# A change to a kernel

A Trainium2 kernel in Tile for eight cores. Each change is traced through the code before it is run; then its result is given, and at the end why.

## The inputs

From the reference program:

~~~python
kernel_name = 'mk_conv_seq_d2_conv_nchw512_956cf8'
~~~

The reference program's inputs, by name, type and shape, before any split over the cores:

~~~text
x: bfloat16 [8, 512, 32, 32]
L0_conv_Wq: bfloat16 [512, 512]
L0_conv_bq: bfloat16 [512]
L0_conv_Wk: bfloat16 [512, 512]
L0_conv_bk: bfloat16 [512]
L0_conv_Wv: bfloat16 [512, 512]
L0_conv_bv: bfloat16 [512]
L0_conv_Wo: bfloat16 [512, 512]
L0_conv_bo: bfloat16 [512]
L0_conv_gamma: bfloat16 [512]
L0_conv_beta: bfloat16 [512]
L1_conv_gamma: bfloat16 [512]
L1_conv_beta: bfloat16 [512]
L1_conv_wq: bfloat16 [512, 512]
L1_conv_bq: bfloat16 [512]
L1_conv_wk: bfloat16 [512, 512]
L1_conv_bk: bfloat16 [512]
L1_conv_wv: bfloat16 [512, 512]
L1_conv_bv: bfloat16 [512]
L1_conv_wp: bfloat16 [512, 512]
L1_conv_bp: bfloat16 [512]
~~~

## The kernel

This version passes the check below.

~~~python
from concourse import bass, mybir
from concourse.kernels.custom_comms.mesh import tile_mesh_allgather_device
from concourse.masks import make_identity
from concourse.replica_groups import get_dma_mask_from_physical, logical_to_physical_core_id
BF = mybir.dt.bfloat16
F32 = mybir.dt.float32
AF = mybir.ActivationFunctionType
ALU = mybir.AluOpType
ENG = mybir.EngineType
AX = mybir.AxisListType
P = 128
C = 512
N = 1024
CC = 4
NH = 8
HD = 64
EPS = 1e-5
SAFE = 64.0
GS = 2
GROUPS = [list(range(8))]
BLOCKS = [(0, 256), (256, 256), (512, 256), (768, 256)]
PIECES = [(0, 0, 4), (1, 0, 4), (2, 0, 2), (2, 2, 4), (3, 0, 1), (3, 1, 2), (3, 2, 3), (3, 3, 4)]
def input_shard_spec():
    return {"x": (("core_a", "core_b", "hbm"), None, None, None)}
def kernel(tc, ins, outs):
    nc = tc.nc
    out_v = outs[0].rearrange("r (a p) h w -> p (r a) (h w)", p=P)
    out_r = outs[0].rearrange("r (a p) h w -> p r a (h w)", p=P)
    x_v = ins["x"][0].rearrange("(a p) h w -> p a (h w)", p=P)
    def nat(name):
        return ins[name].rearrange("(a p) c -> p a c", p=P)
    with (
        tc.sbuf_pool(name="keep", bufs=1) as keep,
        tc.sbuf_pool(name="small", bufs=4) as small,
        tc.psum_pool(name="pss", bufs=3) as pss,
        tc.psum_pool(name="psm", bufs=2) as psm,
        tc.manual_schedule(engines={ENG.PE, ENG.Activation}),
    ):
        def s_tile():
            return pss.tile([P, 2, 512], F32, name="s")
        def m_tile(shape, dt=F32):
            return psm.tile(shape, dt, name="m", tag="m")
        xs = keep.tile([P, CC, N], BF, name="xs")
        qT = [keep.tile([P, N], BF, name=f"qT{p}") for p in range(4)]
        kT = [keep.tile([P, N], BF, name=f"kT{p}") for p in range(4)]
        V = keep.tile([P, 8, NH, HD + 1], BF, name="V")
        WoT = keep.tile([P, CC, C], BF, name="WoT")
        MT = keep.tile([P, CC, C], BF, name="MT")
        WpT = keep.tile([P, CC, C], BF, name="WpT")
        x1 = keep.tile([P, CC, N], BF, name="x1")
        cols = keep.tile([P, 40], F32, name="cols")
        colsb = keep.tile([P, 40], BF, name="colsb")
        idn = keep.tile([P, P], BF, name="idn")
        onesc = keep.tile([P, P], BF, name="onesc")
        ones = keep.tile([P, P], BF, name="ones")
        gmat = keep.tile([P, P], F32, name="gmat")
        nhalf = keep.tile([P, CC], F32, name="nhalf")
        hmat = keep.tile([P, P], F32, name="hmat")
        onesf = keep.tile([P, P], F32, name="onesf")
        idnf = keep.tile([P, P], F32, name="idnf")
        okc = keep.tile([P, 4], F32, name="okc")
        bq2 = keep.tile([P, CC], F32, name="bq2")
        bv2 = keep.tile([P, CC], F32, name="bv2")
        bv2b = keep.tile([P, CC], BF, name="bv2b")
        bo2 = keep.tile([P, CC], F32, name="bo2")
        u1 = keep.tile([P, CC], F32, name="u1")
        bp2 = keep.tile([P, CC], F32, name="bp2")
        A1 = keep.tile([P, CC], F32, name="A1")
        B1 = keep.tile([P, CC], F32, name="B1")
        VEC = ["L0_conv_gamma", "L0_conv_beta", "L0_conv_bq", "L0_conv_bv", "L0_conv_bo", "L1_conv_gamma", "L1_conv_beta", "L1_conv_bq", "L1_conv_bv", "L1_conv_bp"]
        ix = {n: i * 4 for i, n in enumerate(VEC)}
        def col(name, a):
            return cols[:, ix[name] + a: ix[name] + a + 1]
        def colb(name, a):
            return colsb[:, ix[name] + a: ix[name] + a + 1]
        def gn_affine(pool, gps):
            gam = cols[:, ix["L1_conv_gamma"]:ix["L1_conv_gamma"] + 4].unsqueeze(2)
            bet = cols[:, ix["L1_conv_beta"]:ix["L1_conv_beta"] + 4].unsqueeze(2)
            gs = pool.tile([P, CC, 2], F32, name="gs")
            nc.vector.tensor_copy(gs[:], gps[:])
            gv = pool.tile([P, CC, 1], F32, name="gv")
            m3 = pool.tile([P, CC, 1], F32, name="m3")
            nc.vector.tensor_tensor(m3[:], gs[:, :, 0:1], gs[:, :, 0:1], ALU.mult)
            nc.vector.scalar_tensor_tensor(gv[:], gs[:, :, 1:2], EPS, m3[:], op0=ALU.add, op1=ALU.subtract)
            nc.gpsimd.tensor_tensor(gv[:], gv[:], nhalf[:].unsqueeze(2), ALU.pow)
            nc.vector.scalar_tensor_tensor(m3[:], gs[:, :, 0:1], -1.0, gam, op0=ALU.mult, op1=ALU.mult)
            nc.vector.tensor_tensor(A1[:].unsqueeze(2), gv[:], gam, ALU.mult)
            nc.vector.tensor_tensor(m3[:], m3[:], gv[:], ALU.mult)
            nc.vector.tensor_tensor(B1[:].unsqueeze(2), m3[:], bet, ALU.add)
        with tc.sbuf_pool(name="l0", bufs=1) as l0, tc.sbuf_pool(name="ptp", bufs=4) as ptp:
            WqT = l0.tile([P, CC, C], BF, name="WqT")
            WkT = l0.tile([P, CC, C], BF, name="WkT")
            WvT = l0.tile([P, CC, C], BF, name="WvT")
            wv1 = l0.tile([P, CC, C], BF, name="wv1")
            wp1T = l0.tile([P, CC, C], BF, name="wp1T")
            wq1 = l0.tile([P, CC, C], BF, name="wq1")
            wk1 = l0.tile([P, CC, C], BF, name="wk1")
            xn = l0.tile([P, CC, N], BF, name="xn")
            o_sb = [l0.tile([P, 8, P], BF, name=f"o{p}") for p in range(4)]
            oT = [l0.tile([P, N], BF, name=f"oT{p}") for p in range(4)]
            vta = l0.tile([12, P], BF, name="vta")
            vtb = l0.tile([28, P], BF, name="vtb")
            def vec_load(i):
                t, j = (vta, i) if i < 3 else (vtb, i - 3)
                nc.sync.dma_start(out=t[4 * j:4 * j + 4, :], in_=ins[VEC[i]].rearrange("(a p) -> a p", p=P))
            for c in range(CC):
                nc.sync.dma_start(out=xs[:, c, :], in_=x_v[:, c, :])
            for i in range(3):
                vec_load(i)
            nc.sync.dma_start(out=wq1[:], in_=nat("L1_conv_wq"))
            nc.sync.dma_start(out=wk1[:], in_=nat("L1_conv_wk"))
            nc.sync.dma_start_transpose(out=WqT[:], in_=ins["L0_conv_Wq"][:, :])
            nc.sync.dma_start_transpose(out=WkT[:], in_=ins["L0_conv_Wk"][:, :])
            nc.sync.dma_start_transpose(out=WvT[:], in_=ins["L0_conv_Wv"][:, :])
            for i in range(3, len(VEC)):
                vec_load(i)
            nc.sync.dma_start_transpose(out=WoT[:], in_=ins["L0_conv_Wo"][:, :])
            nc.sync.dma_start_transpose(out=wp1T[:], in_=ins["L1_conv_wp"][:, :])
            nc.sync.dma_start(out=wv1[:], in_=nat("L1_conv_wv"))
            nc.vector.memset(onesc[:], 1.0 / C)
            warm = l0.tile([P, 512], BF, name="warm")
            nc.vector.memset(warm[:], 0.0)
            nc.vector.memset(ones[:], 1.0)
            nc.vector.memset(nhalf[:], -0.5)
            epst = l0.tile([P, 1], F32, name="epst")
            nc.vector.memset(epst[:], EPS)
            lnw = l0.tile([P, 1], F32, name="lnw")
            nc.scalar.activation(lnw[:], epst[:], AF.Ln)
            def warm_pe(k):
                w = s_tile()
                for i in range(k):
                    nc.tensor.matmul(w[:, i % 2, :], onesc[:], warm[:], start=True, stop=True)
            make_identity(nc, idn[:])
            nc.vector.memset(gmat[:], 1.0 / 16)
            g3 = gmat[:].rearrange("p (g i) -> p g i", i=16)
            nc.gpsimd.affine_select(out=g3, in_=g3, compare_op=ALU.is_ge, fill=0.0, base=0,
                                    pattern=[[-16, 8], [0, 16]], channel_multiplier=1)
            nc.gpsimd.affine_select(out=g3, in_=g3, compare_op=ALU.is_ge, fill=0.0, base=15,
                                    pattern=[[16, 8], [0, 16]], channel_multiplier=-1)
            nc.vector.memset(hmat[:], 0.0)
            nc.vector.memset(onesf[:], 1.0)
            nc.gpsimd.tensor_copy(idnf[:], idn[:])
            for j in range(2):
                nc.vector.memset(hmat[j * HD:(j + 1) * HD, j * HD:(j + 1) * HD], HD ** -0.5)
            nc.vector.memset(V[:, :, :, HD:HD + 1], 1.0)
            sq = l0.tile([P, CC, N], BF, name="sq")
            warm_pe(6)
            mean_ps, ex2_ps = s_tile(), s_tile()
            for c in range(CC):
                nc.vector.tensor_tensor(sq[:, c, :], xs[:, c, :], xs[:, c, :], ALU.mult)
            def stat_mm(ps, src, c):
                for h in range(2):
                    nc.tensor.matmul(ps[:, h, :], onesc[:], src[:, c, h * 512:(h + 1) * 512],
                                     start=(c == 0), stop=(c == CC - 1))
            for ps, src, c in ((mean_ps, xs, 0), (ex2_ps, sq, 0), (mean_ps, xs, 1), (mean_ps, xs, 2), (ex2_ps, sq, 1),
                               (mean_ps, xs, 3), (ex2_ps, sq, 2), (ex2_ps, sq, 3)):
                stat_mm(ps, src, c)
            def vec_cols(t, o, n):
                m = m_tile([P, n], BF)
                nc.tensor.transpose(m[:], t[:], idn[0:n, 0:n])
                nc.vector.tensor_copy(cols[:, o:o + n], m[:])
                nc.vector.tensor_copy(colsb[:, o:o + n], m[:])
            vec_cols(vta, 0, 12)
            warm_pe(6)
            mean = l0.tile([P, N], BF, name="mean")
            msq = l0.tile([P, 2, 512], F32, name="msq")
            var = [l0.tile([P, 512], F32, name=f"var{h}") for h in range(2)]
            rstd = [l0.tile([P, 512], BF, name=f"rstd{h}") for h in range(2)]
            for h in range(2):
                nc.scalar.activation(msq[:, h, :], mean_ps[:, h, :], AF.Square)
            for h in range(2):
                nc.scalar.copy(mean[:, h * 512:(h + 1) * 512], mean_ps[:, h, :])
            for h in range(2):
                nc.vector.scalar_tensor_tensor(var[h][:], ex2_ps[:, h, :], 0.0, msq[:, h, :],
                                               op0=ALU.max, op1=ALU.subtract)
                nc.vector.tensor_scalar(var[h][:], var[h][:], 0.0, None, op0=ALU.max)
            for h in range(2):
                nc.scalar.activation(var[h][:], var[h][:], AF.Ln, bias=epst[:])
            for h in range(2):
                nc.scalar.activation(rstd[h][:], var[h][:], AF.Exp, scale=-0.5)
            for h in range(2):
                sl = slice(h * 512, (h + 1) * 512)
                for c in range(CC):
                    (nc.vector, nc.gpsimd)[h].tensor_tensor(xn[:, c, sl], xs[:, c, sl], mean[:, sl], ALU.subtract)
                    nc.vector.tensor_scalar(xn[:, c, sl], xn[:, c, sl], col("L0_conv_gamma", c), None, op0=ALU.mult)
                for c in range(CC):
                    nc.vector.tensor_tensor(xn[:, c, sl], xn[:, c, sl], rstd[h][:], ALU.mult)
            gm = {}
            kS = sq
            def qk_quantum(p, which, h):
                w, dst = ((WqT, qT), (WkT, kT))[which]
                m = m_tile([P, 512])
                for c in range(CC):
                    nc.tensor.matmul(m[:], w[:, c, p * P:(p + 1) * P], xn[:, c, h * 512:(h + 1) * 512],
                                     start=(c == 0), stop=(c == CC - 1))
                if p == 0 and which == 0:
                    nc.scalar.activation(dst[p][:, h * 512:(h + 1) * 512], m[:], AF.Identity, bias=bq2[:, p:p + 1])
                elif p == 0:
                    nc.scalar.copy(dst[p][:, h * 512:(h + 1) * 512], m[:])
                elif which == 0:
                    nc.vector.tensor_scalar(dst[p][:, h * 512:(h + 1) * 512], m[:], bq2[:, p:p + 1], None, op0=ALU.add)
                else:
                    nc.vector.tensor_copy(dst[p][:, h * 512:(h + 1) * 512], m[:])
                if h == 0:
                    gm[p, which] = small.tile([P, 2], F32, name=f"gm{which}")
                nc.vector.tensor_reduce(gm[p, which][:, h:h + 1], dst[p][:, h * 512:(h + 1) * 512], axis=AX.X,
                                        op=ALU.max, apply_absolute_value=True)
            def guard(p):
                gq, gk = gm[p, 0], gm[p, 1]
                mq = small.tile([P, 1], F32, name="mq")
                nc.vector.tensor_tensor(mq[:], gq[:, 0:1], gq[:, 1:2], ALU.max)
                prod = small.tile([P, 1], F32, name="prod")
                nc.vector.tensor_scalar(prod[:], gk[:, 0:1], gk[:, 1:2], mq[:], op0=ALU.max, op1=ALU.mult)
                m = m_tile([P, 1])
                nc.tensor.matmul(m[:], hmat[:], prod[:], start=True, stop=True)
                nc.vector.tensor_scalar(okc[:, p:p + 1], m[:], SAFE, None, op0=ALU.is_le)
                for h in range(2):
                    nc.vector.tensor_scalar(kS[:, p, h * 512:(h + 1) * 512], kT[p][:, h * 512:(h + 1) * 512],
                                            okc[:, p:p + 1], None, op0=ALU.mult)
            def v_quantum(nt):
                m = m_tile([P, 512])
                for c in range(CC):
                    nc.tensor.matmul(m[:], xn[:, c, nt * P:(nt + 1) * P], WvT[:, c, :],
                                     start=(c == 0), stop=(c == CC - 1))
                nc.vector.tensor_copy(V[:, nt, :, 0:HD], m[:].rearrange("p (h d) -> p h d", d=HD))
            PT = {}
            def s_unit_mm(p, h, kt):
                s = s_tile()
                for j in range(2):
                    nc.tensor.matmul(s[:, j, :], kS[j * HD:(j + 1) * HD, p, kt * P:(kt + 1) * P],
                                     qT[p][j * HD:(j + 1) * HD, h * 512:(h + 1) * 512], start=True, stop=True)
                return s
            def s_unit_exp(s, p, h, kt):
                if (p, h) not in PT:
                    PT[p, h] = ptp.tile([P, 8, 2, 512], BF, name="PT")
                nc.scalar.activation(PT[p, h][:, kt, :, :], s[:], AF.Exp, scale=HD ** -0.5)
            def pv_quantum(p, h, j):
                m = m_tile([P, 4, HD + 1])
                for qt in range(4):
                    for kt in range(8):
                        nc.tensor.matmul(m[:, qt, :], PT[p, h][:, kt, j, qt * P:(qt + 1) * P],
                                         V[:, kt, 2 * p + j, :], start=(kt == 0), stop=(kt == 7))
                rd = small.tile([P, 4, 1], F32, name="rd")
                nc.vector.reciprocal(rd[:], m[:, :, HD:HD + 1])
                nc.vector.tensor_tensor(o_sb[p][:, h * 4:(h + 1) * 4, j * HD:(j + 1) * HD], m[:, :, 0:HD],
                                        rd[:].to_broadcast([P, 4, HD]), ALU.mult)
            def t_quantum(p, h):
                m = m_tile([P, 4, P], BF)
                for qt in range(4):
                    nc.tensor.transpose(m[:, qt, :], o_sb[p][:, h * 4 + qt, :], idn[:])
                nc.vector.tensor_copy(oT[p][:, h * 512:(h + 1) * 512], m[:].rearrange("p a b -> p (a b)"))
            def fold2(dst, lhs, rhs, c0):
                m = s_tile()
                for i in range(2):
                    c = c0 + i
                    for a in range(CC):
                        nc.tensor.matmul(m[:, i, :], lhs[:, a, c * P:(c + 1) * P], rhs[:, a, :],
                                         start=(a == 0), stop=(a == CC - 1))
                nc.scalar.copy(dst[:, c0:c0 + 2, :], m[:])
            def bias_fold(dst, w, vec, add):
                m = m_tile([P, CC])
                for oc in range(CC):
                    for a in range(CC):
                        nc.tensor.matmul(m[:, oc:oc + 1], w[:, a, oc * P:(oc + 1) * P],
                                         vec[:, a:a + 1] if isinstance(vec, bass.AP) else colb(vec, a),
                                         start=(a == 0), stop=(a == CC - 1))
                if add is None:
                    nc.vector.tensor_copy(dst[:], m[:])
                else:
                    nc.vector.tensor_tensor(dst[:], m[:], cols[:, ix[add]:ix[add] + 4], ALU.add)
            def qk_fill(p):
                return [lambda p=p, w=w, h=h: qk_quantum(p, w, h) for h in range(2) for w in range(2)]
            def v_fill(lo, hi):
                return [lambda nt=nt: v_quantum(nt) for nt in range(lo, hi)]
            def pv_fill(p, h):
                return [lambda p=p, h=h, j=j: pv_quantum(p, h, j) for j in range(2)]
            def t_fill(p, h):
                return [lambda p=p, h=h: t_quantum(p, h)]
            fold2(MT, wq1, wk1, 0)
            bias_fold(bq2, WqT, "L0_conv_beta", "L0_conv_bq")
            qk_quantum(0, 0, 0)
            qk_quantum(0, 1, 0)
            v_quantum(0)
            qk_quantum(0, 1, 1)
            qk_quantum(0, 0, 1)
            for nt in range(1, 4):
                v_quantum(nt)
            guard(0)
            v_quantum(4)
            fills = []
            def at(pos, f):
                fills.append((pos, f))
            def gd(p):
                return lambda: guard(p)
            f = qk_fill(1)
            v = v_fill(5, 8)
            c = pv_fill(0, 0)
            for pos, q in ((2, v[0]), (4, f[0]), (4, f[1]), (6, f[2]), (8, f[3]), (8, v[1]), (10, v[2]), (12, c[0]),
                           (12, gd(1)), (14, c[1]), (16, lambda: vec_cols(vtb, 12, 28))):
                at(pos, q)
            for p in (1, 2):
                f, b_, c = qk_fill(p + 1), pv_fill(p - 1, 1), pv_fill(p, 0)
                for pos, q in ((2, t_fill(p - 1, 0)[0]), (2, f[0]), (4, b_[0]), (4, f[1]), (6, f[2]), (8, f[3]), (8, b_[1]),
                               (10, c[0]), (12, t_fill(p - 1, 1)[0]), (12, gd(p + 1)), (14 if p == 1 else 18, c[1])):
                    at(16 * p + pos, q)
            bfold = [lambda: (bias_fold(bv2, WvT, "L0_conv_beta", "L0_conv_bv"),
                              nc.vector.tensor_copy(bv2b[:], bv2[:])),
                     lambda: bias_fold(bo2, WoT, bv2b[:], "L0_conv_bo")]
            wo0 = [lambda oc=oc: wo_quantum(oc, 0) for oc in range(CC)]
            b_, c = pv_fill(2, 1), pv_fill(3, 0)
            for pos, q in ((52, b_[0]), (52, t_fill(2, 0)[0]), (54, b_[1]), (56, bfold[0]), (56, t_fill(2, 1)[0]),
                           (58, c[0]), (58, bfold[1]), (60, c[1]), (62, t_fill(3, 0)[0]), (62, wo0[0]),
                           (64, wo0[1]), (64, wo0[2]), (64, wo0[3])):
                at(pos, q)
            stats = l0.tile([P, CC, 2, 6], F32, name="stats")
            def wo_quantum(oc, h):
                m = m_tile([P, 512])
                for p in range(4):
                    nc.tensor.matmul(m[:], WoT[:, p, oc * P:(oc + 1) * P], oT[p][:, h * 512:(h + 1) * 512],
                                     start=(p == 0), stop=(p == 3))
                sl = slice(h * 512, (h + 1) * 512)
                nc.vector.scalar_tensor_tensor(x1[:, oc, sl], m[:], bo2[:, oc:oc + 1], xs[:, oc, sl],
                                               op0=ALU.add, op1=ALU.add)
                nc.vector.bn_stats(stats[:, oc, h, :], x1[:, oc, sl])
            units = [(p, h, kt) for p in range(4) for h in range(2) for kt in range(8)]
            done = 0
            for g in range(0, 64, GS):
                grp = units[g:g + GS]
                ss = [s_unit_mm(*u) for u in grp]
                for sg, u in zip(ss, grp):
                    s_unit_exp(sg, *u)
                while done < len(fills) and fills[done][0] <= min(g + GS, 64):
                    fills[done][1]()
                    done += 1
            assert done == len(fills)
            for j in range(2):
                pv_quantum(3, 1, j)
            fold2(MT, wq1, wk1, 2)
            t_quantum(3, 1)
            for oc in range(CC):
                wo_quantum(oc, 1)
            mv = l0.tile([P, CC, 2], F32, name="mv")
            for oc in range(CC):
                nc.vector.bn_aggr(mv[:, oc, :], stats[:, oc, :, :])
            m2 = l0.tile([P, CC, 1], F32, name="m2")
            nc.vector.tensor_tensor(m2[:], mv[:, :, 0:1], mv[:, :, 0:1], ALU.mult)
            nc.vector.tensor_tensor(mv[:, :, 1:2], mv[:, :, 1:2], m2[:], ALU.add)
            fold2(WpT, wv1, wp1T, 0)
            gps = m_tile([P, CC, 2])
            nc.tensor.matmul(gps[:].rearrange("p a b -> p (a b)"), gmat[:], mv[:].rearrange("p a b -> p (a b)"),
                             start=True, stop=True)
            fold2(WpT, wv1, wp1T, 2)
            bias_fold(u1, wk1, "L1_conv_bq", None)
            bias_fold(bp2, wp1T, "L1_conv_bv", "L1_conv_bp")
            gn_affine(l0, gps)
        with (
            tc.sbuf_pool(name="l1", bufs=1, reuse_waits="tile") as l1,
            tc.sbuf_pool(name="l1b", bufs=2, reuse_waits="tile") as l1b,
        ):
            h1 = [l1.tile([P, N], BF, name=f"h1_{c}") for c in range(CC)]
            q1 = [l1.tile([P, N], BF, name=f"q1_{c}") for c in range(CC)]
            v1 = l1.tile([P, 8, C], BF, name="v1")
            sc1 = l1.tile([P, 1], F32, name="sc1")
            sq1 = l1.tile([P, 2, CC, N], BF, name="sq1")
            xr = l1.tile([P, CC, N], BF, name="xr")
            P1 = [l1.tile([P, 8, nb], BF, name=f"P1_{b}") for b, (n0, nb) in enumerate(BLOCKS)]
            ob = [l1.tile([P, hi - lo, BLOCKS[b][1]], BF, name=f"ob_{i}") for i, (b, lo, hi) in enumerate(PIECES)]
            gath = [l1.tile([P, 7, hi - lo, BLOCKS[b][1]], BF, name=f"ga_{i}") for i, (b, lo, hi) in enumerate(PIECES)]
            def make_h1():
                for h in range(2):
                    sl = slice(h * 512, (h + 1) * 512)
                    for c in range(CC):
                        if c % 2 == 0:
                            nc.vector.tensor_scalar(h1[c][:, sl], x1[:, c, sl], A1[:, c:c + 1], B1[:, c:c + 1],
                                                    op0=ALU.mult, op1=ALU.add)
                        else:
                            nc.scalar.activation(h1[c][:, sl], x1[:, c, sl], AF.Identity,
                                                 scale=A1[:, c:c + 1], bias=B1[:, c:c + 1])
            make_h1()
            def q1_quantum(oc, h):
                m = m_tile([P, 512])
                for c in range(CC):
                    nc.tensor.matmul(m[:], MT[:, c, oc * P:(oc + 1) * P], h1[c][:, h * 512:(h + 1) * 512],
                                     start=(c == 0), stop=(c == CC - 1))
                nc.vector.tensor_scalar(q1[oc][:, h * 512:(h + 1) * 512], m[:], u1[:, oc:oc + 1], None, op0=ALU.add)
            def v1_quantum(nt):
                m = m_tile([P, 512])
                for c in range(CC):
                    nc.tensor.matmul(m[:], h1[c][:, nt * P:(nt + 1) * P], WpT[:, c, :],
                                     start=(c == 0), stop=(c == CC - 1))
                nc.scalar.copy(v1[:, nt, :], m[:])
            def make_q1():
                for h in range(2):
                    for oc in range(CC):
                        q1_quantum(oc, h)
                for c in range(CC):
                    nc.vector.tensor_scalar(xr[:, c, :], x1[:, c, :], bp2[:, c:c + 1], None, op0=ALU.add)
            make_q1()
            def s1_unit(b, u):
                n0, nb = BLOCKS[b]
                per = 512 // nb
                s = s_tile()
                for i in range(2 * per):
                    mt = u * 2 * per + i
                    for c in range(CC):
                        nc.tensor.matmul(s[:, i // per, (i % per) * nb:(i % per + 1) * nb],
                                         h1[c][:, mt * P:(mt + 1) * P], q1[c][:, n0:n0 + nb],
                                         start=(c == 0), stop=(c == CC - 1))
                nc.scalar.activation(
                    P1[b][:, u * 2 * per:(u + 1) * 2 * per, :].rearrange("p a n -> p (a n)"),
                    s[:].rearrange("p a n -> p (a n)"), AF.Exp, scale=sc1[:])
            rds = {}
            def den1(b):
                n0, nb = BLOCKS[b]
                d = m_tile([P, nb])
                if b < nblk - 1:
                    t4 = l1b.tile([P, 4, nb], BF, name="t4")
                    nc.vector.tensor_tensor(t4[:], P1[b][:, 0:4, :], P1[b][:, 4:8, :], ALU.add)
                    t2 = l1b.tile([P, 2, nb], BF, name="t2")
                    nc.vector.tensor_tensor(t2[:], t4[:, 0:2, :], t4[:, 2:4, :], ALU.add)
                    t1 = l1b.tile([P, 1, nb], BF, name="t1")
                    nc.vector.tensor_tensor(t1[:], t2[:, 0:1, :], t2[:, 1:2, :], ALU.add)
                    nc.tensor.matmul(d[:], ones[:], t1[:, 0, :], start=True, stop=True)
                else:
                    for mt in range(8):
                        nc.tensor.matmul(d[:], ones[:], P1[b][:, mt, :], start=(mt == 0), stop=(mt == 7))
                rds[b] = l1b.tile([P, nb], F32, name="rden")
                nc.vector.reciprocal(rds[b][:], d[:])
            def pv1(b, oc, npo):
                n0, nb = BLOCKS[b]
                m = m_tile([P, npo, nb])
                for i in range(npo):
                    for mt in range(8):
                        nc.tensor.matmul(m[:, i, :], v1[:, mt, (oc + i) * P:(oc + i + 1) * P], P1[b][:, mt, :],
                                         start=(mt == 0), stop=(mt == 7))
                t = l1b.tile([P, npo, nb], BF, name="t")
                nc.vector.tensor_tensor(t[:], m[:], rds[b][:].unsqueeze(1).to_broadcast([P, npo, nb]), ALU.mult)
                i, lo = next((i, lo) for i, (pb, lo, hi) in enumerate(PIECES) if pb == b and lo <= oc < hi)
                nc.vector.tensor_tensor(ob[i][:, oc - lo:oc - lo + npo, :], t[:], xr[:, oc:oc + npo, n0:n0 + nb], ALU.add)
            nblk = len(BLOCKS)
            nu = [8 * nb // 1024 for _, nb in BLOCKS]
            for i, src in enumerate((h1, q1)):
                for c in range(CC):
                    nc.scalar.activation(sq1[:, i, c, :], src[c][:], AF.Square)
            for nt in range(4):
                v1_quantum(nt)
            nrm = m_tile([P, 2, 8])
            for i in range(2):
                for nt in range(8):
                    for c in range(CC):
                        nc.tensor.matmul(nrm[:, i, nt:nt + 1], sq1[:, i, c, nt * P:(nt + 1) * P], ones[:, 0:1],
                                         start=(c == 0), stop=(c == CC - 1))
            nmax = l1.tile([P, 2], F32, name="nmax")
            nc.vector.tensor_reduce(nmax[:], nrm[:], axis=AX.X, op=ALU.max)
            gmax = l1.tile([1, 2], F32, name="gmax")
            v1_quantum(4)
            ntr = m_tile([1, 2, P])
            for i in range(2):
                nc.tensor.transpose(ntr[:, i, :], nmax[:, i:i + 1], idnf[:])
            okps = m_tile([1, 4])
            nc.tensor.matmul(okps[:], onesf[:, 0:1], okc[:], start=True, stop=True)
            nc.vector.tensor_reduce(gmax[:], ntr[:], axis=AX.X, op=ALU.max)
            okall = l1.tile([1, 5], F32, name="okall")
            nc.vector.tensor_scalar(gmax[:], gmax[:], 1e15, None, op0=ALU.min)
            nc.vector.tensor_scalar(gmax[:, 0:1], gmax[:, 0:1], gmax[:, 1:2], None, op0=ALU.mult)
            nc.vector.tensor_scalar(okall[:, 4:5], gmax[:, 0:1], SAFE * SAFE * C, None, op0=ALU.is_le)
            for nt in range(5, 7):
                v1_quantum(nt)
            okb = m_tile([P, 1])
            nc.tensor.matmul(okb[:], onesf[0:1, :], okall[:, 4:5], start=True, stop=True)
            nc.vector.tensor_scalar(sc1[:], okb[:], C ** -0.5, None, op0=ALU.mult)
            v1_quantum(7)
            nc.vector.tensor_scalar(okall[:, 0:4], okps[:], P - 0.5, None, op0=ALU.is_ge)
            okm = l1.tile([1, 1], F32, name="okm")
            nc.vector.tensor_reduce(okm[:], okall[:], axis=AX.X, op=ALU.min)
            okr = l1.tile([1, 8, 1], F32, name="okr")
            tile_mesh_allgather_device(tc, okr[:], okm[:], "R p f -> S p R f", replica_groups=GROUPS)
            nc.vector.tensor_reduce(okm[:], okr[:].rearrange("p r f -> p (r f)"), axis=AX.X, op=ALU.min)
            oki = l1.tile([1, 1], mybir.dt.int32, name="oki")
            nc.vector.tensor_copy(oki[:], okm[:])
            all_safe = nc.values_load(oki[0:1, 0:1], min_val=0, max_val=1)
            s1_unit(0, 0)
            s1_unit(0, 1)
            for b in range(nblk):
                if b + 1 < nblk:
                    s1_unit(b + 1, 0)
                    den1(b)
                    pv1(b, 0, 2)
                    s1_unit(b + 1, 1)
                    pv1(b, 2, 2)
                else:
                    den1(b)
                    for oc in range(CC):
                        pv1(b, oc, 1)
            with tc.collective(replica_groups=GROUPS, shared_outs=[g[:] for g in gath], sems=len(PIECES)) as cc:
                for arm in tc.SwitchCoreId([ENG.Pool, ENG.SP], n=128):
                    rank = arm.logical % 8
                    base = arm.logical - rank
                    if rank == 0:
                        cc.wait_entry_barrier(synchronizes=[g[:] for g in gath])
                        inc = sum(bin(get_dma_mask_from_physical(logical_to_physical_core_id(base + r), arm.pa.phys)).count("1")
                                  for r in range(1, 8))
                        for i, (b, lo, hi) in enumerate(PIECES):
                            n0, nb = BLOCKS[b]
                            cc.wait_inc(cc.sems[i], inc, acquire=[gath[i][:]])
                            nc.sync.dma_start(out=out_v[:, lo:hi, n0:n0 + nb], in_=ob[i][:])
                            if hi - lo == CC:
                                nc.sync.dma_start(out=out_v[:, 4:32, n0:n0 + nb],
                                                  in_=gath[i][:].rearrange("p r a n -> p (r a) n"))
                            else:
                                for a in range(lo, hi):
                                    nc.sync.dma_start(out=out_r[:, 1:8, a, n0:n0 + nb], in_=gath[i][:, :, a - lo, :])
                    else:
                        dst = logical_to_physical_core_id(base)
                        mask = get_dma_mask_from_physical(arm.pa.phys, dst)
                        for i in range(len(PIECES)):
                            cc.remote_dma(gath[i][:, rank - 1, :, :], ob[i][:], remote_sem=cc.sems[i],
                                          pid=dst % 8, routing_id=arm.pa.rid, dma_engine_mask=mask)
            with tc.If(all_safe == 0):
                with tc.sbuf_pool(name="slow", bufs=2) as sl2:
                    o2 = sq1[:, 0, :, :].rearrange("p a (t d) -> p a t d", d=P)
                    every = sq1[:, 1, :, :].rearrange("p a n -> p (a n)").rearrange("p (r f) -> p r f", r=8)
                    def softmax_T(s, scale):
                        mx = sl2.tile([P, 1], F32, name="mx")
                        nc.vector.tensor_reduce(mx[:], s[:].rearrange("p a n -> p (a n)"), axis=AX.X, op=ALU.max)
                        nc.vector.tensor_scalar(mx[:], mx[:], -scale, None, op0=ALU.mult)
                        e = sl2.tile([P, N], BF, name="e")
                        nc.scalar.activation(e[:], s[:].rearrange("p a n -> p (a n)"), AF.Exp, scale=scale, bias=mx[:])
                        m = m_tile([P, 8, P], BF)
                        for kt in range(8):
                            nc.tensor.transpose(m[:, kt, :], e[:, kt * P:(kt + 1) * P], idn[:])
                        pt = sl2.tile([P, 8, P], BF, name="pt")
                        nc.vector.tensor_copy(pt[:], m[:])
                        return pt
                    for p in range(4):
                        for j in range(2):
                            for qt in range(8):
                                s = s_tile()
                                for h in range(2):
                                    nc.tensor.matmul(s[:, h, :], qT[p][j * HD:(j + 1) * HD, qt * P:(qt + 1) * P],
                                                     kT[p][j * HD:(j + 1) * HD, h * 512:(h + 1) * 512],
                                                     start=True, stop=True)
                                pt = softmax_T(s, HD ** -0.5)
                                m = m_tile([P, HD + 1])
                                for kt in range(8):
                                    nc.tensor.matmul(m[:], pt[:, kt, :], V[:, kt, 2 * p + j, :],
                                                     start=(kt == 0), stop=(kt == 7))
                                rd = sl2.tile([P, 1], F32, name="srd")
                                nc.vector.reciprocal(rd[:], m[:, HD:HD + 1])
                                nc.vector.tensor_scalar(o2[:, p, qt, j * HD:(j + 1) * HD], m[:, 0:HD], rd[:], None,
                                                        op0=ALU.mult)
                    for p in range(4):
                        m = m_tile([P, 8, P], BF)
                        for qt in range(8):
                            nc.tensor.transpose(m[:, qt, :], o2[:, p, qt, :], idn[:])
                        nc.vector.tensor_copy(q1[p][:], m[:].rearrange("p a b -> p (a b)"))
                    st2 = sl2.tile([P, CC, 2, 6], F32, name="st2")
                    mv2 = sl2.tile([P, CC, 2], F32, name="mv2")
                    for oc in range(CC):
                        for h in range(2):
                            sl = slice(h * 512, (h + 1) * 512)
                            m = m_tile([P, 512])
                            for p in range(4):
                                nc.tensor.matmul(m[:], WoT[:, p, oc * P:(oc + 1) * P], q1[p][:, sl],
                                                 start=(p == 0), stop=(p == 3))
                            nc.vector.scalar_tensor_tensor(x1[:, oc, sl], m[:], bo2[:, oc:oc + 1], xs[:, oc, sl],
                                                           op0=ALU.add, op1=ALU.add)
                            nc.vector.bn_stats(st2[:, oc, h, :], x1[:, oc, sl])
                        nc.vector.bn_aggr(mv2[:, oc, :], st2[:, oc, :, :])
                    m4 = sl2.tile([P, CC, 1], F32, name="m4")
                    nc.vector.tensor_tensor(m4[:], mv2[:, :, 0:1], mv2[:, :, 0:1], ALU.mult)
                    nc.vector.tensor_tensor(mv2[:, :, 1:2], mv2[:, :, 1:2], m4[:], ALU.add)
                    gps2 = m_tile([P, CC, 2])
                    nc.tensor.matmul(gps2[:].rearrange("p a b -> p (a b)"), gmat[:],
                                     mv2[:].rearrange("p a b -> p (a b)"), start=True, stop=True)
                    gn_affine(sl2, gps2)
                    make_h1()
                    make_q1()
                    for nt in range(8):
                        v1_quantum(nt)
                    for qt in range(8):
                        qs = slice(qt * P, (qt + 1) * P)
                        s = s_tile()
                        for h in range(2):
                            for c in range(CC):
                                nc.tensor.matmul(s[:, h, :], q1[c][:, qs], h1[c][:, h * 512:(h + 1) * 512],
                                                 start=(c == 0), stop=(c == CC - 1))
                        pt = softmax_T(s, C ** -0.5)
                        d = m_tile([P, P])
                        for mt in range(8):
                            nc.tensor.matmul(d[:], ones[:], pt[:, mt, :], start=(mt == 0), stop=(mt == 7))
                        rd = sl2.tile([P, P], F32, name="srd1")
                        nc.vector.reciprocal(rd[:], d[:])
                        for oc in range(CC):
                            m = m_tile([P, P])
                            for mt in range(8):
                                nc.tensor.matmul(m[:], v1[:, mt, oc * P:(oc + 1) * P], pt[:, mt, :],
                                                 start=(mt == 0), stop=(mt == 7))
                            t = sl2.tile([P, P], BF, name="st")
                            nc.vector.tensor_tensor(t[:], m[:], rd[:], ALU.mult)
                            nc.vector.tensor_tensor(xr[:, oc, qs], t[:], xr[:, oc, qs], ALU.add)
                    for q8 in range(8):
                        qs = slice(q8 * P, (q8 + 1) * P)
                        mine = sl2.tile([P, 512], BF, name="mine")
                        nc.vector.tensor_copy(mine[:].rearrange("p (a n) -> p a n", a=CC), xr[:, :, qs])
                        tile_mesh_allgather_device(tc, every, mine[:], "R p f -> S p R f", replica_groups=GROUPS)
                        nc.sync.dma_start(out=out_v[:, :, qs], in_=every.rearrange("p r (a n) -> p (r a) n", a=CC))
~~~

## The check

Each version is built for the chip and then run in the instruction-level simulator with its race detector on. The run must end, and the outputs must be finite and agree with the reference within bounds. A version can fail by a data race, a semaphore race, a deadlock, NaN or inf, wrong values, a read of memory that it has not written, or a refusal by the build. The simulator fills memory that was never written with NaN and refuses most reads of bytes that still belong to an earlier tile. Tile gives a tile its slot at its first write; tiles of one tag take their slots in the order in which the code first writes them, while other ready work may be reordered; a deadlock over slots is found when the kernel is built. The race detector takes semaphore waits and drains, with what follows from them, as order. Queue order serves between TensorE's matmuls and transposes, except in the row-tile case below; on another engine it does not order a compute instruction's write after an earlier compute instruction's read, whatever the distance. It also counts as data races, when nothing orders them, two engines on one PSUM bank and 32-partition quadrant, reads included; two matmuls from different row tiles of one tiling mode into one bank and quadrant; and two Pool instructions in which different Q7 cores both read or both write the same 16 partitions, the cores being counted from each operand's start partition. A wait on an engine's compute instruction covers its earlier compute instructions. Most reads of SBUF or PSUM bytes last written under another tensor's name are refused, padding included.

## Change 1, to the kernel above

~~~diff
--- before.py
+++ after.py
@@ -1,3 +1,4 @@
+from contextlib import ExitStack
 from concourse import bass, mybir
 from concourse.kernels.custom_comms.mesh import tile_mesh_allgather_device
 from concourse.masks import make_identity
@@ -107,7 +108,7 @@
                 nc.sync.dma_start(out=xs[:, c, :], in_=x_v[:, c, :])
             for i in range(3):
                 vec_load(i)
-            nc.sync.dma_start(out=wq1[:], in_=nat("L1_conv_wq"))
+            nc.sync.dma_start(out=wq1[:, :, 0:256], in_=nat("L1_conv_wq")[:, :, 0:256])
             nc.sync.dma_start(out=wk1[:], in_=nat("L1_conv_wk"))
             nc.sync.dma_start_transpose(out=WqT[:], in_=ins["L0_conv_Wq"][:, :])
             nc.sync.dma_start_transpose(out=WkT[:], in_=ins["L0_conv_Wk"][:, :])
@@ -117,6 +118,7 @@
             nc.sync.dma_start_transpose(out=WoT[:], in_=ins["L0_conv_Wo"][:, :])
             nc.sync.dma_start_transpose(out=wp1T[:], in_=ins["L1_conv_wp"][:, :])
             nc.sync.dma_start(out=wv1[:], in_=nat("L1_conv_wv"))
+            nc.sync.dma_start(out=wq1[:, :, 256:512], in_=nat("L1_conv_wq")[:, :, 256:512])
             nc.vector.memset(onesc[:], 1.0 / C)
             warm = l0.tile([P, 512], BF, name="warm")
             nc.vector.memset(warm[:], 0.0)
@@ -178,13 +180,14 @@
                 nc.scalar.activation(var[h][:], var[h][:], AF.Ln, bias=epst[:])
             for h in range(2):
                 nc.scalar.activation(rstd[h][:], var[h][:], AF.Exp, scale=-0.5)
-            for h in range(2):
+            def normalise(h):
                 sl = slice(h * 512, (h + 1) * 512)
                 for c in range(CC):
                     (nc.vector, nc.gpsimd)[h].tensor_tensor(xn[:, c, sl], xs[:, c, sl], mean[:, sl], ALU.subtract)
                     nc.vector.tensor_scalar(xn[:, c, sl], xn[:, c, sl], col("L0_conv_gamma", c), None, op0=ALU.mult)
                 for c in range(CC):
                     nc.vector.tensor_tensor(xn[:, c, sl], xn[:, c, sl], rstd[h][:], ALU.mult)
+            normalise(0)
             gm = {}
             kS = sq
             def qk_quantum(p, which, h):
@@ -222,7 +225,8 @@
                 for c in range(CC):
                     nc.tensor.matmul(m[:], xn[:, c, nt * P:(nt + 1) * P], WvT[:, c, :],
                                      start=(c == 0), stop=(c == CC - 1))
-                nc.vector.tensor_copy(V[:, nt, :, 0:HD], m[:].rearrange("p (h d) -> p h d", d=HD))
+                (nc.scalar.copy if nt < 5 else nc.vector.tensor_copy)(V[:, nt, :, 0:HD],
+                                                                      m[:].rearrange("p (h d) -> p h d", d=HD))
             PT = {}
             def s_unit_mm(p, h, kt):
                 s = s_tile()
@@ -278,6 +282,7 @@
                 return [lambda p=p, h=h: t_quantum(p, h)]
             fold2(MT, wq1, wk1, 0)
             bias_fold(bq2, WqT, "L0_conv_beta", "L0_conv_bq")
+            normalise(1)
             qk_quantum(0, 0, 0)
             qk_quantum(0, 1, 0)
             v_quantum(0)
@@ -292,25 +297,24 @@
                 fills.append((pos, f))
             def gd(p):
                 return lambda: guard(p)
-            f = qk_fill(1)
-            v = v_fill(5, 8)
-            c = pv_fill(0, 0)
-            for pos, q in ((2, v[0]), (4, f[0]), (4, f[1]), (6, f[2]), (8, f[3]), (8, v[1]), (10, v[2]), (12, c[0]),
-                           (12, gd(1)), (14, c[1]), (16, lambda: vec_cols(vtb, 12, 28))):
-                at(pos, q)
-            for p in (1, 2):
-                f, b_, c = qk_fill(p + 1), pv_fill(p - 1, 1), pv_fill(p, 0)
-                for pos, q in ((2, t_fill(p - 1, 0)[0]), (2, f[0]), (4, b_[0]), (4, f[1]), (6, f[2]), (8, f[3]), (8, b_[1]),
-                               (10, c[0]), (12, t_fill(p - 1, 1)[0]), (12, gd(p + 1)), (14 if p == 1 else 18, c[1])):
-                    at(16 * p + pos, q)
             bfold = [lambda: (bias_fold(bv2, WvT, "L0_conv_beta", "L0_conv_bv"),
                               nc.vector.tensor_copy(bv2b[:], bv2[:])),
                      lambda: bias_fold(bo2, WoT, bv2b[:], "L0_conv_bo")]
             wo0 = [lambda oc=oc: wo_quantum(oc, 0) for oc in range(CC)]
-            b_, c = pv_fill(2, 1), pv_fill(3, 0)
-            for pos, q in ((52, b_[0]), (52, t_fill(2, 0)[0]), (54, b_[1]), (56, bfold[0]), (56, t_fill(2, 1)[0]),
-                           (58, c[0]), (58, bfold[1]), (60, c[1]), (62, t_fill(3, 0)[0]), (62, wo0[0]),
-                           (64, wo0[1]), (64, wo0[2]), (64, wo0[3])):
+            v = v_fill(5, 8)
+            f = [None] + [qk_fill(p) for p in (1, 2, 3)]
+            pv = [[pv_fill(p, h) for h in range(2)] for p in range(4)]
+            t = [[t_fill(p, h)[0] for h in range(2)] for p in range(4)]
+            for pos, q in (
+                    (2, f[1][0]), (4, f[1][1]), (6, f[1][2]), (8, f[1][3]), (10, v[0]), (12, gd(1)), (14, v[1]),
+                    (16, v[2]),
+                    (18, f[2][0]), (20, f[2][1]), (22, pv[0][0][0]), (24, f[2][2]), (24, pv[0][0][1]), (26, f[2][3]),
+                    (28, t[0][0]), (28, pv[0][1][0]), (30, gd(2)), (32, pv[0][1][1]),
+                    (34, f[3][0]), (34, t[0][1]), (36, f[3][1]), (38, pv[1][0][0]), (40, f[3][2]), (40, pv[1][0][1]),
+                    (42, f[3][3]), (44, t[1][0]), (44, pv[1][1][0]), (46, gd(3)), (48, pv[1][1][1]),
+                    (50, pv[2][0][0]), (50, t[1][1]), (52, pv[2][0][1]), (54, pv[2][1][0]), (54, t[2][0]),
+                    (56, pv[2][1][1]), (58, bfold[0]), (58, t[2][1]), (58, pv[3][0][0]), (60, pv[3][0][1]),
+                    (62, bfold[1]), (62, t[3][0]), (62, wo0[0]), (64, wo0[1]), (64, wo0[2]), (64, wo0[3])):
                 at(pos, q)
             stats = l0.tile([P, CC, 2, 6], F32, name="stats")
             def wo_quantum(oc, h):
@@ -356,6 +360,7 @@
         with (
             tc.sbuf_pool(name="l1", bufs=1, reuse_waits="tile") as l1,
             tc.sbuf_pool(name="l1b", bufs=2, reuse_waits="tile") as l1b,
+            ExitStack() as coll,
         ):
             h1 = [l1.tile([P, N], BF, name=f"h1_{c}") for c in range(CC)]
             q1 = [l1.tile([P, N], BF, name=f"q1_{c}") for c in range(CC)]
@@ -388,7 +393,7 @@
                 for c in range(CC):
                     nc.tensor.matmul(m[:], h1[c][:, nt * P:(nt + 1) * P], WpT[:, c, :],
                                      start=(c == 0), stop=(c == CC - 1))
-                nc.scalar.copy(v1[:, nt, :], m[:])
+                (nc.vector.tensor_copy if nt < 3 else nc.scalar.copy)(v1[:, nt, :], m[:])
             def make_q1():
                 for h in range(2):
                     for oc in range(CC):
@@ -439,13 +444,13 @@
                 nc.vector.tensor_tensor(ob[i][:, oc - lo:oc - lo + npo, :], t[:], xr[:, oc:oc + npo, n0:n0 + nb], ALU.add)
             nblk = len(BLOCKS)
             nu = [8 * nb // 1024 for _, nb in BLOCKS]
-            for i, src in enumerate((h1, q1)):
-                for c in range(CC):
-                    nc.scalar.activation(sq1[:, i, c, :], src[c][:], AF.Square)
-            for nt in range(4):
+            for c in range(CC):
+                nc.gpsimd.tensor_tensor(sq1[:, 0, c, :], h1[c][:], h1[c][:], ALU.mult)
+                nc.scalar.activation(sq1[:, 1, c, :], q1[c][:], AF.Square)
+            for nt in range(3):
                 v1_quantum(nt)
             nrm = m_tile([P, 2, 8])
-            for i in range(2):
+            for i in (1, 0):
                 for nt in range(8):
                     for c in range(CC):
                         nc.tensor.matmul(nrm[:, i, nt:nt + 1], sq1[:, i, c, nt * P:(nt + 1) * P], ones[:, 0:1],
@@ -453,34 +458,38 @@
             nmax = l1.tile([P, 2], F32, name="nmax")
             nc.vector.tensor_reduce(nmax[:], nrm[:], axis=AX.X, op=ALU.max)
             gmax = l1.tile([1, 2], F32, name="gmax")
-            v1_quantum(4)
+            okall = l1.tile([1, 5], F32, name="okall")
+            v1_quantum(3)
             ntr = m_tile([1, 2, P])
             for i in range(2):
                 nc.tensor.transpose(ntr[:, i, :], nmax[:, i:i + 1], idnf[:])
+            nc.vector.tensor_reduce(gmax[:], ntr[:], axis=AX.X, op=ALU.max)
             okps = m_tile([1, 4])
             nc.tensor.matmul(okps[:], onesf[:, 0:1], okc[:], start=True, stop=True)
-            nc.vector.tensor_reduce(gmax[:], ntr[:], axis=AX.X, op=ALU.max)
-            okall = l1.tile([1, 5], F32, name="okall")
             nc.vector.tensor_scalar(gmax[:], gmax[:], 1e15, None, op0=ALU.min)
             nc.vector.tensor_scalar(gmax[:, 0:1], gmax[:, 0:1], gmax[:, 1:2], None, op0=ALU.mult)
             nc.vector.tensor_scalar(okall[:, 4:5], gmax[:, 0:1], SAFE * SAFE * C, None, op0=ALU.is_le)
-            for nt in range(5, 7):
-                v1_quantum(nt)
+            nc.vector.tensor_scalar(okall[:, 0:4], okps[:], P - 0.5, None, op0=ALU.is_ge)
+            v1_quantum(4)
             okb = m_tile([P, 1])
             nc.tensor.matmul(okb[:], onesf[0:1, :], okall[:, 4:5], start=True, stop=True)
             nc.vector.tensor_scalar(sc1[:], okb[:], C ** -0.5, None, op0=ALU.mult)
-            v1_quantum(7)
-            nc.vector.tensor_scalar(okall[:, 0:4], okps[:], P - 0.5, None, op0=ALU.is_ge)
+            s1_unit(0, 0)
             okm = l1.tile([1, 1], F32, name="okm")
             nc.vector.tensor_reduce(okm[:], okall[:], axis=AX.X, op=ALU.min)
             okr = l1.tile([1, 8, 1], F32, name="okr")
-            tile_mesh_allgather_device(tc, okr[:], okm[:], "R p f -> S p R f", replica_groups=GROUPS)
+            cc = coll.enter_context(tc.collective(replica_groups=GROUPS, sems=len(PIECES) + 1,
+                                                  shared_outs=[okr[:]] + [g[:] for g in gath]))
+            cc.remote_dma_broadcast_einops(okr[:], okm[:], remote_sem=cc.sems[len(PIECES)], repeat="R p f -> S p R f")
+            cc.wait_inc(cc.sems[len(PIECES)], 16, acquire=[okr[:]])
             nc.vector.tensor_reduce(okm[:], okr[:].rearrange("p r f -> p (r f)"), axis=AX.X, op=ALU.min)
             oki = l1.tile([1, 1], mybir.dt.int32, name="oki")
             nc.vector.tensor_copy(oki[:], okm[:])
             all_safe = nc.values_load(oki[0:1, 0:1], min_val=0, max_val=1)
-            s1_unit(0, 0)
+            v1_quantum(5)
             s1_unit(0, 1)
+            v1_quantum(6)
+            v1_quantum(7)
             for b in range(nblk):
                 if b + 1 < nblk:
                     s1_unit(b + 1, 0)
@@ -492,30 +501,29 @@
                     den1(b)
                     for oc in range(CC):
                         pv1(b, oc, 1)
-            with tc.collective(replica_groups=GROUPS, shared_outs=[g[:] for g in gath], sems=len(PIECES)) as cc:
-                for arm in tc.SwitchCoreId([ENG.Pool, ENG.SP], n=128):
-                    rank = arm.logical % 8
-                    base = arm.logical - rank
-                    if rank == 0:
-                        cc.wait_entry_barrier(synchronizes=[g[:] for g in gath])
-                        inc = sum(bin(get_dma_mask_from_physical(logical_to_physical_core_id(base + r), arm.pa.phys)).count("1")
-                                  for r in range(1, 8))
-                        for i, (b, lo, hi) in enumerate(PIECES):
-                            n0, nb = BLOCKS[b]
-                            cc.wait_inc(cc.sems[i], inc, acquire=[gath[i][:]])
-                            nc.sync.dma_start(out=out_v[:, lo:hi, n0:n0 + nb], in_=ob[i][:])
-                            if hi - lo == CC:
-                                nc.sync.dma_start(out=out_v[:, 4:32, n0:n0 + nb],
-                                                  in_=gath[i][:].rearrange("p r a n -> p (r a) n"))
-                            else:
-                                for a in range(lo, hi):
-                                    nc.sync.dma_start(out=out_r[:, 1:8, a, n0:n0 + nb], in_=gath[i][:, :, a - lo, :])
-                    else:
-                        dst = logical_to_physical_core_id(base)
-                        mask = get_dma_mask_from_physical(arm.pa.phys, dst)
-                        for i in range(len(PIECES)):
-                            cc.remote_dma(gath[i][:, rank - 1, :, :], ob[i][:], remote_sem=cc.sems[i],
-                                          pid=dst % 8, routing_id=arm.pa.rid, dma_engine_mask=mask)
+            for arm in tc.SwitchCoreId([ENG.Pool, ENG.SP], n=128):
+                rank = arm.logical % 8
+                base = arm.logical - rank
+                if rank == 0:
+                    inc = sum(bin(get_dma_mask_from_physical(logical_to_physical_core_id(base + r), arm.pa.phys)).count("1")
+                              for r in range(1, 8))
+                    for i, (b, lo, hi) in enumerate(PIECES):
+                        n0, nb = BLOCKS[b]
+                        cc.wait_inc(cc.sems[i], inc, acquire=[gath[i][:]])
+                        nc.sync.dma_start(out=out_v[:, lo:hi, n0:n0 + nb], in_=ob[i][:])
+                        if hi - lo == CC:
+                            nc.sync.dma_start(out=out_v[:, 4:32, n0:n0 + nb],
+                                              in_=gath[i][:].rearrange("p r a n -> p (r a) n"))
+                        else:
+                            for a in range(lo, hi):
+                                nc.sync.dma_start(out=out_r[:, 1:8, a, n0:n0 + nb], in_=gath[i][:, :, a - lo, :])
+                else:
+                    dst = logical_to_physical_core_id(base)
+                    mask = get_dma_mask_from_physical(arm.pa.phys, dst)
+                    for i in range(len(PIECES)):
+                        cc.remote_dma(gath[i][:, rank - 1, :, :], ob[i][:], remote_sem=cc.sems[i],
+                                      pid=dst % 8, routing_id=arm.pa.rid, dma_engine_mask=mask)
+            coll.close()
             with tc.If(all_safe == 0):
                 with tc.sbuf_pool(name="slow", bufs=2) as sl2:
                     o2 = sq1[:, 0, :, :].rearrange("p a (t d) -> p a t d", d=P)
~~~

### Trace

1. Hunks in order.
   - `ExitStack` import.
   - `wq1` load split into columns 0:256 and 256:512, the second part issued late on SP.
   - The normalise loop becomes `normalise(h)`; h=1 moves behind `bias_fold(bq2, ...)`.
   - `v_quantum` evacuates through ScalarE for nt<5.
   - The fill tables are rewritten (tags `m`, `s`, `PT`; buffers V, qT, kT, o_sb, oT, cols).
   - `ExitStack() as coll` joins the l1 `with`.
   - `v1` evacuation is VectorE for nt<3.
   - `sq1` half 0 is squared on Pool; `nrm` runs i=1, then i=0.
   - The ok chain and the v1 order move.
   - `tile_mesh_allgather_device` becomes a broadcast inside one collective with 9 semaphores; the explicit entry barrier of the final gather goes; `coll.close()` is added.

2. `wq1` split. `fold2(MT, wq1, wk1, 0)` has c=0,1 and reads `lhs[:, a, c * P:(c + 1) * P]`, columns 0..255, which the first DMA wrote. `fold2(MT, wq1, wk1, 2)` reads 256..511 after the 64 units, and the second DMA wrote those. Together they cover [P, 4, 512], so nothing is left unfilled.

3. `normalise(1)`. It writes xn columns 512..1023. Do any readers come sooner? `fold2` reads wq1 and wk1; `bias_fold(bq2, WqT, "L0_conv_beta", "L0_conv_bq")` reads WqT, colsb 4..7 and cols 8..11. `vec_cols(vta, 0, 12)` wrote these. The first reader of h=1 is `qk_quantum(0, 1, 1)`, after the call. Operands are SBUF, so Pool's subtract is legal.

4. `v_quantum` on ScalarE. PSUM source and a bf16 SBUF destination V[:, nt, :, 0:64] suit ScalarE. The ones column 64 is still written by the VectorE memset. PE and ACT follow program order, and each copy follows its own matmuls, so no cycle comes from this line.

5. Fill positions. The loop advances only while `fills[done][0] <= min(g + GS, 64)`, so the list must ascend: 2,4,6,8,10,12,14,16,18,20,22,24,24,26,28,28,30,32,34,34,36,38,40,40,42,44,44,46,48,50,50,52,54,54,56,58,58,58,60,62,62,62,62,64,64,64. It ascends and the last group g=62 reaches 64, so the `assert` holds.

6. Attention order. Units of pair 1 start at 16, and `gd(1)` is at 12; pair 2 at 32, with `gd(2)` at 30; pair 3 at 48, with `gd(3)` at 46. `pv[0][0][0]` at 22 needs V for nt 0..7, and `v[2]` is at 16. `t[0][0]` at 28 follows `pv[0][0][1]` at 24; `t[3][0]` at 62 follows `pv[3][0][1]` at 60. Each head pair is complete before its transpose.

7. PT slots, four. The fifth tile PT[2,0] is first written at unit 32, needing PT[0,0] free: `pv[0][0][1]` ran at 24. PT[2,1] at 40 needs `pv[0][1][1]` at 32. PT[3,0] at 48 needs 40. PT[3,1] at 56 needs `pv[1][1][1]`, at 48. Every release precedes its reuse in the PE and ACT streams.

8. Items of the old table against the new. qk_fill, v_fill, pv_fill, t_fill, gd, bfold and wo0 all recur. The old first table ended in `(16, lambda: vec_cols(vtb, 12, 28))`. Does the new table, or any other added line, hold that call? The added tuples run from `(2, f[1][0])` to `(64, wo0[3])` and none names `vtb`. The only surviving call is `vec_cols(vta, 0, 12)`. `vtb` is still loaded by `vec_load(3..9)`, but nothing transposes it.

9. Who else writes cols or colsb columns 12..39? Both tiles come from `keep` and are written only in `vec_cols`: `nc.vector.tensor_copy(cols[:, o:o + n], m[:])` and its colsb twin. With o=0, n=12 only columns 0..11 are written. The indices are `i * 4` along VEC: gamma 0, beta 4, bq 8, L0 bv 12, L0 bo 16, L1 gamma 20, beta 24, bq 28, bv 32, bp 36.

10. First reader. `bfold[0]` at 58 runs `bias_fold(bv2, WvT, "L0_conv_beta", "L0_conv_bv")`. Its matmuls read colsb 4..7, which are written. Then `nc.vector.tensor_tensor(dst[:], m[:], cols[:, ix[add]:ix[add] + 4], ALU.add)` reads cols[:, 12:16], bytes no instruction wrote. Those bytes hold the NaN fill; bv2, bv2b, bo2 (cols 16..19 as well) and x1 are computed from them. `gn_affine` reads 20..27 and `bias_fold(u1, ...)` colsb 28..31, also never written. This does not depend on schedule.

11. Names. The new `t`, `f`, `pv`, `v` sit in the kernel scope; `vec_load` and `pv1` bind their own `t`. `okall` is now made before its uses. `okall[:, 0:4]` is written from okps before `okm` is reduced.

12. Layer 1. `sq1[:, 0]` on Pool is a bf16 SBUF product, legal; the i=1,0 order of `nrm` fills distinct columns with start on each group's own first matmul, nothing interleaved between open groups. `v1` still gets nt 0..7 before `pv1(0, ...)`.

13. Collective. The removed `cc.wait_entry_barrier(synchronizes=...)` stood in rank 0's arm and named gath. Now `cc.wait_inc(cc.sems[len(PIECES)], 16, acquire=[okr[:]])` precedes the sends. Whether the broadcast awaits entry, and whether 16 is its full count, lies in helper code that is left out. This stays open and occurs after step 10's read in program order.

14. Weighing. The collective is a possible fault on unseen lines. The lost `vec_cols(vtb, 12, 28)` is a certain one on all eight cores: cols 12..15 are read at position 58 without a writer. The forecast is a read of never-written memory, with NaN as its visible alternative.

Verdict before the run: it reads memory that it has not written, or goes out of bounds (chance of passing: 3 in 100).

### Result

The version read memory that it had not written, or went out of bounds.

~~~text
concourse.bass_interp.WorkerFailure: Worker process crashed during simulation: 1 (exit code 1), 2 (exit code 1), 3 (exit code 1), 4 (exit code 1), 5 (exit code 1), 6 (exit code 1), 7 (exit code 1), 8 (exit code 1)
Worker 1 raised RuntimeError: Attempt to read data for sbuf tensor cols_122 (id: 20) accessed memory that's uninitialized
(The other workers' errors are in this exception's `raised`, and on stderr.)
~~~

## Trying a fix

Step 8 of the trace found the dropped `vec_cols(vtb, 12, 28)` and step 10 its first reader. The message's tensor, `cols_122`, is `cols`, whose columns 12 to 39 no remaining call fills; 122 and id 20 are labels, not columns. The rewritten table has to hold that call again, ahead of `bfold[0]` at 58.

~~~diff
--- before.py
+++ after.py
@@ -308,5 +308,5 @@
             for pos, q in (
                     (2, f[1][0]), (4, f[1][1]), (6, f[1][2]), (8, f[1][3]), (10, v[0]), (12, gd(1)), (14, v[1]),
-                    (16, v[2]),
+                    (16, v[2]), (16, lambda: vec_cols(vtb, 12, 28)),
                     (18, f[2][0]), (20, f[2][1]), (22, pv[0][0][0]), (24, f[2][2]), (24, pv[0][0][1]), (26, f[2][3]),
                     (28, t[0][0]), (28, pv[0][1][0]), (30, gd(2)), (32, pv[0][1][1]),
~~~

The call fills columns 12 to 39 of `cols` and `colsb` before `bfold[0]`, `u1`, `bp2` and `gn_affine` read them. Position 16 keeps the list ascending, and its `m` tile is released by two VectorE copies, as before. The new collective was never reached: this push gives 2 from each of eight senders, so 16 fits, but whether entering through the broadcast also protects `gath` rests on unseen code. That is the main risk left. Chance of passing: 77 in 100.

The patched version passed the check.

The run confirms that the restored entry removes the refused read and that the new collective and the new fill order pass this check; the patched version was not run on a chip. The patch cures the fault and gives up no part of the change. Other positions from 2 to 58 ahead of `bfold[0]` would also precede the first reader. The other hunks passed only together, so none is proven alone.

## Why change 1 failed

The rule that decides the case comes from the check: most reads of memory that the version has not written are refused, and VectorE's read of `cols` here is one of them. Before the change, the last entry of the first fill table, at position 16, protected these columns, since it ran before the fills that read them.

By the code a chip would be harmed: whatever bytes SBUF held would serve as every bias but `L0_conv_bq` and as the second layer's gamma and beta (not run).

The trace in hindsight. Steps 8 to 10 decided it. One detail is false: step 5 lists four entries at 62 where the table has three (`bfold[1]`, `t[3][0]`, `wo0[0]`); the list still ascends, so its conclusion holds. Step 13 left open whether the broadcast awaits entry and whether 16 is its full count. This broadcast with `repeat=` is a push in which each of the 8 senders adds 2 to every receiver's semaphore, 16 in all. The patched version keeps the same collective lines and passed the check, so the removed `cc.wait_entry_barrier` caused no reported race there; nothing about the chip follows from that.

To carry over. When a table of deferred calls is rewritten, match every old entry against the new table, and for each dropped one find who else writes its destination columns before the first read.
